# Filler matmuls on the tensor engine through the last combine block and the expert-selection reduction

A Trainium2 kernel in raw Bass, reviewed for correctness before it was run.

## The reference

~~~python
import numpy as np
import jax
import jax.numpy as jnp
def _softmax(x, axis=-1):
    return jax.nn.softmax(x, axis=axis)
def _gelu(x):
    return jax.nn.gelu(x, approximate=True)
def _silu(x):
    return jax.nn.silu(x)
def _sigmoid(x):
    return jax.nn.sigmoid(x)
def _layernorm(x, axis=-1, eps=1e-05):
    m = jnp.mean(x, axis=axis, keepdims=True)
    v = jnp.var(x, axis=axis, keepdims=True)
    return (x - m) / jnp.sqrt(v + eps)
def _scatter_add(tgt, idx, src, axis=0):
    return tgt.at[idx].add(src)
def _segment_sum(src, seg, n):
    return jax.ops.segment_sum(src, seg, n)
kernel_name = 'mk_xattn_ffn_d2_seqx_r4_0dec0f'
def setup_inputs(seed: int=0):
    np.random.seed(seed)
    _w = jnp.asarray
    def _rec_inputs():
        import jax
        import jax.numpy as jnp
        _rk = jax.random.key(seed)
        x = 7.22e-05 + 1 * jax.random.normal(jax.random.fold_in(_rk, 1), (4, 512, 512), jnp.float32)
        _lenS = 512 - jax.random.randint(jax.random.fold_in(_rk, 7), (4,), 0, max(1, 512 // 4) + 1, jnp.int32)
        _lenS2 = 512 - jax.random.randint(jax.random.fold_in(_rk, 8), (4,), 0, max(1, 512 // 4) + 1, jnp.int32)
        _ctx_1024P = jax.random.normal(jax.random.fold_in(_rk, 11), (4, 16, 256), jnp.float32)
        _ctx_1024c = jax.random.dirichlet(jax.random.fold_in(_rk, 511), 0.3 * jnp.ones((16,), jnp.float32), (4, 512))
        _ctx_1024t = jnp.einsum('bsk,bkd->bsd', _ctx_1024c, _ctx_1024P)
        _ctx_1024t = _ctx_1024t * jax.lax.rsqrt(jnp.mean(jnp.square(_ctx_1024t)) + 1e-12) * 0.953939
        ctx_1024 = 2.81802e-05 + 1.00001 * (_ctx_1024t + 0.3 * jax.random.normal(jax.random.fold_in(_rk, 611), (4, 512, 256), jnp.float32))
        return (x, ctx_1024)
    x, ctx_1024 = _rec_inputs()
    def _L0_xattn_setup():
        import jax, jax.numpy as jnp
        import numpy as np
        key = jax.random.key(seed)
        ks = jax.random.split(key, 6)
        B, L, N, C, D = (8, 128, 512, 256, 128)
        return {'teacher_logits': jax.random.normal(ks[0], (B, L, N), dtype=jnp.float32), 'teacher_features': jax.random.normal(ks[1], (B, N, C), dtype=jnp.float32), 'Wq': jax.random.normal(ks[2], (D, C), dtype=jnp.float32) * (1.0 / np.sqrt(C)), 'bq': jnp.zeros((D,), dtype=jnp.float32), 'Wk': jax.random.normal(ks[3], (D, C), dtype=jnp.float32) * (1.0 / np.sqrt(C)), 'bk': jnp.zeros((D,), dtype=jnp.float32)}
    _L0_xattn_all = _L0_xattn_setup()
    _L0_xattn_in = {k: v for k, v in _L0_xattn_all.items() if k in ('Wq', 'bq', 'Wk', 'bk')}
    del _L0_xattn_all
    def _L0_ffn_setup():
        import jax, jax.numpy as jnp
        import numpy as np
        B, T, D, F, E, K = (2, 256, 512, 192, 16, 2)
        key = jax.random.key(seed)
        k0, k1, k2, k3, k4 = jax.random.split(key, 5)
        scale = 0.02
        return {'x': jax.random.normal(k0, (B, T, D), dtype=jnp.float32), 'router_w': jax.random.normal(k1, (D, E), dtype=jnp.float32) * scale, 'gate_w': jax.random.normal(k2, (E, D, F), dtype=jnp.float32) * scale, 'up_w': jax.random.normal(k3, (E, D, F), dtype=jnp.float32) * scale, 'down_w': jax.random.normal(k4, (E, F, D), dtype=jnp.float32) * scale}
    _L0_ffn_all = _L0_ffn_setup()
    _L0_ffn_in = {k: v for k, v in _L0_ffn_all.items() if k in ('router_w', 'gate_w', 'up_w', 'down_w')}
    del _L0_ffn_all
    def _L1_xattn_setup():
        import jax, jax.numpy as jnp
        import numpy as np
        B_, L_, D_MODEL = (4, 512, 256)
        D_STATE, D_CONV, EXPAND = (16, 4, 2)
        D_INNER = EXPAND * D_MODEL
        DT_RANK = (D_MODEL + 15) // 16
        def silu(x):
            return x * jax.nn.sigmoid(x)
        key = jax.random.key(seed)
        ks = jax.random.split(key, 10)
        f32 = jnp.float32
        hidden_states = jax.random.normal(ks[0], (B_, L_, D_MODEL), dtype=f32)
        z = jax.random.normal(ks[1], (B_, D_INNER, L_), dtype=f32)
        in_proj_w = jax.random.normal(ks[2], (D_INNER, D_MODEL), dtype=f32) * 0.02
        conv_w = jax.random.normal(ks[3], (D_INNER, 1, D_CONV), dtype=f32) * 0.1
        conv_b = jax.random.normal(ks[4], (D_INNER,), dtype=f32) * 0.02
        x_proj_w = jax.random.normal(ks[5], (DT_RANK + 2 * D_STATE, D_INNER), dtype=f32) * 0.02
        dt_proj_w = jax.random.uniform(ks[6], (D_INNER, DT_RANK), dtype=f32, minval=-DT_RANK ** (-0.5), maxval=DT_RANK ** (-0.5))
        dt = jnp.exp(jax.random.uniform(ks[7], (D_INNER,), dtype=f32, minval=np.log(0.001), maxval=np.log(0.1)))
        dt_proj_b = jnp.log(jnp.expm1(dt))
        A_log = jnp.log(jnp.broadcast_to(jnp.arange(1, D_STATE + 1, dtype=f32), (D_INNER, D_STATE)))
        D = jnp.ones((D_INNER,), f32)
        return {'hidden_states': hidden_states, 'z': z, 'in_proj_w': in_proj_w, 'conv_w': conv_w, 'conv_b': conv_b, 'x_proj_w': x_proj_w, 'dt_proj_w': dt_proj_w, 'dt_proj_b': dt_proj_b, 'A_log': A_log, 'D': D}
    _L1_xattn_all = _L1_xattn_setup()
    _L1_xattn_in = {k: v for k, v in _L1_xattn_all.items() if k in ('in_proj_w', 'conv_w', 'conv_b', 'x_proj_w', 'dt_proj_w', 'dt_proj_b', 'A_log', 'D')}
    del _L1_xattn_all
    def _L1_ffn_setup():
        import jax, jax.numpy as jnp
        import numpy as np
        B, S, D = (2, 1024, 512)
        E, DFF = (8, 2048)
        TOP_K = 2
        key = jax.random.key(seed)
        ks = jax.random.split(key, 4)
        scale_in = 1.0 / np.sqrt(D)
        scale_ff = 1.0 / np.sqrt(DFF)
        return {'hidden_states': jax.random.normal(ks[0], (B, S, D), dtype=jnp.float32), 'gate_w': jax.random.normal(ks[1], (E, D), dtype=jnp.float32) * scale_in, 'w1': jax.random.normal(ks[2], (E, D, DFF), dtype=jnp.float32) * scale_in, 'b1': jnp.zeros((E, DFF), dtype=jnp.float32), 'w2': jax.random.normal(ks[3], (E, DFF, D), dtype=jnp.float32) * scale_ff, 'b2': jnp.zeros((E, D), dtype=jnp.float32)}
    _L1_ffn_all = _L1_ffn_setup()
    _L1_ffn_in = {k: v for k, v in _L1_ffn_all.items() if k in ('gate_w', 'w1', 'b1', 'w2', 'b2')}
    del _L1_ffn_all
    return {'x': x, 'ctx_1024': ctx_1024, 'L0_xattn_Wq': _L0_xattn_in['Wq'], 'L0_xattn_bq': _L0_xattn_in['bq'], 'L0_xattn_Wk': _L0_xattn_in['Wk'], 'L0_xattn_bk': _L0_xattn_in['bk'], 'L0_ffn_router_w': _L0_ffn_in['router_w'], 'L0_ffn_gate_w': _L0_ffn_in['gate_w'], 'L0_ffn_up_w': _L0_ffn_in['up_w'], 'L0_ffn_down_w': _L0_ffn_in['down_w'], 'L1_xattn_in_proj_w': _L1_xattn_in['in_proj_w'], 'L1_xattn_conv_w': _L1_xattn_in['conv_w'], 'L1_xattn_conv_b': _L1_xattn_in['conv_b'], 'L1_xattn_x_proj_w': _L1_xattn_in['x_proj_w'], 'L1_xattn_dt_proj_w': _L1_xattn_in['dt_proj_w'], 'L1_xattn_dt_proj_b': _L1_xattn_in['dt_proj_b'], 'L1_xattn_A_log': _L1_xattn_in['A_log'], 'L1_xattn_D': _L1_xattn_in['D'], 'L1_ffn_gate_w': _L1_ffn_in['gate_w'], 'L1_ffn_w1': _L1_ffn_in['w1'], 'L1_ffn_b1': _L1_ffn_in['b1'], 'L1_ffn_w2': _L1_ffn_in['w2'], 'L1_ffn_b2': _L1_ffn_in['b2']}
def reference(x, ctx_1024, L0_xattn_Wq, L0_xattn_bq, L0_xattn_Wk, L0_xattn_bk, L0_ffn_router_w, L0_ffn_gate_w, L0_ffn_up_w, L0_ffn_down_w, L1_xattn_in_proj_w, L1_xattn_conv_w, L1_xattn_conv_b, L1_xattn_x_proj_w, L1_xattn_dt_proj_w, L1_xattn_dt_proj_b, L1_xattn_A_log, L1_xattn_D, L1_ffn_gate_w, L1_ffn_w1, L1_ffn_b1, L1_ffn_w2, L1_ffn_b2):
    import jax
    import jax.numpy as jnp
    def _L0_xattn_ref(teacher_logits, teacher_features, Wq, bq, Wk, bk):
        import jax, jax.numpy as jnp
        import numpy as np
        query = jnp.einsum('bnc,dc->bnd', teacher_features, Wq) + bq
        key = jnp.einsum('bnc,dc->bnd', teacher_features, Wk) + bk
        energy = jnp.einsum('bnd,bmd->bnm', query, key)
        attention = jax.nn.softmax(energy, axis=-1)
        x_m = jnp.einsum('bln,bmn->blm', teacher_logits, attention)
        return x_m
    def _L0_ffn_ref(x, router_w, gate_w, up_w, down_w):
        import jax, jax.numpy as jnp
        import numpy as np
        B, T, D, F, E, K = (2, 256, 512, 192, 16, 2)
        scores = jnp.einsum('btd,de->bte', x, router_w).astype(jnp.float32)
        probs = jax.nn.softmax(scores, axis=-1)
        routing_weights, routing_idx = jax.lax.top_k(probs, K)
        routing_weights = routing_weights / jnp.sum(routing_weights, axis=-1, keepdims=True)
        routing_weights = routing_weights.astype(x.dtype)
        one_hot = jax.nn.one_hot(routing_idx, E, dtype=x.dtype)
        combine = jnp.einsum('btk,btke->bte', routing_weights, one_hot)
        g = jnp.einsum('btd,edf->ebtf', x, gate_w)
        u = jnp.einsum('btd,edf->ebtf', x, up_w)
        h = jax.nn.silu(g) * u
        expert_out = jnp.einsum('ebtf,efd->ebtd', h, down_w)
        out = jnp.einsum('ebtd,bte->btd', expert_out, combine)
        return out
    def _L1_xattn_ref(hidden_states, z, in_proj_w, conv_w, conv_b, x_proj_w, dt_proj_w, dt_proj_b, A_log, D):
        import jax, jax.numpy as jnp
        import numpy as np
        B_, L_, D_MODEL = (4, 512, 256)
        D_STATE, D_CONV, EXPAND = (16, 4, 2)
        D_INNER = EXPAND * D_MODEL
        DT_RANK = (D_MODEL + 15) // 16
        def silu(x):
            return x * jax.nn.sigmoid(x)
        Bsz, L, _ = hidden_states.shape
        d_inner, _, d_conv = conv_w.shape
        dt_rank = dt_proj_w.shape[1]
        d_state = A_log.shape[1]
        x = jnp.einsum('bld,ed->bel', hidden_states, in_proj_w)
        xc = jax.lax.conv_general_dilated(x, conv_w, window_strides=(1,), padding=[(d_conv - 1, 0)], feature_group_count=d_inner, dimension_numbers=('NCH', 'OIH', 'NCH'))
        x = silu(xc + conv_b[None, :, None])
        x_dbl = jnp.einsum('bdl,ed->bel', x, x_proj_w)
        dt_low, Bm, Cm = jnp.split(x_dbl, [dt_rank, dt_rank + d_state], axis=1)
        dt = jnp.einsum('brl,dr->bdl', dt_low, dt_proj_w)
        dt = jax.nn.softplus(dt + dt_proj_b[None, :, None])
        A = -jnp.exp(A_log)
        dt_t = jnp.moveaxis(dt, -1, 0)
        B_t = jnp.moveaxis(Bm, -1, 0)
        C_t = jnp.moveaxis(Cm, -1, 0)
        u_t = jnp.moveaxis(x, -1, 0)
        def step(state, inp):
            d, b, c, u = inp
            dA = jnp.exp(d[..., None] * A)
            state = state * dA + (d * u)[..., None] * b[:, None, :]
            y = jnp.einsum('bdn,bn->bd', state, c)
            return (state, y)
        state0 = jnp.zeros((Bsz, d_inner, d_state), x.dtype)
        _, ys = jax.lax.scan(step, state0, (dt_t, B_t, C_t, u_t))
        y = jnp.moveaxis(ys, 0, 2)
        y = y + D[None, :, None] * x
        y = y * silu(z)
        return jnp.swapaxes(y, 1, 2)
    def _L1_ffn_ref(hidden_states, gate_w, w1, b1, w2, b2):
        import jax, jax.numpy as jnp
        import numpy as np
        B, S, D = (2, 1024, 512)
        E, DFF = (8, 2048)
        TOP_K = 2
        b, s, d = hidden_states.shape
        x = hidden_states.reshape(-1, d)
        router_logits = x @ gate_w.T
        _, sel = jax.lax.top_k(router_logits.sum(axis=0), TOP_K)
        rw = jax.nn.softmax(router_logits[:, sel].astype(jnp.float32), axis=1)
        rw = rw.astype(x.dtype)
        w1s, b1s = (w1[sel], b1[sel])
        w2s, b2s = (w2[sel], b2[sel])
        h = jax.nn.gelu(jnp.einsum('nd,kdf->knf', x, w1s) + b1s[:, None, :])
        y = jnp.einsum('knf,kfd->knd', h, w2s) + b2s[:, None, :]
        out = jnp.einsum('nk,knd->nd', rw, y)
        return out.reshape(b, s, -1)
    x = x + _L0_xattn_ref(_layernorm(x, axis=-1), ctx_1024, L0_xattn_Wq, L0_xattn_bq, L0_xattn_Wk, L0_xattn_bk)
    x = x + _L0_ffn_ref(_layernorm(x, axis=-1), L0_ffn_router_w, L0_ffn_gate_w, L0_ffn_up_w, L0_ffn_down_w)
    x = x + _L1_xattn_ref(ctx_1024, _layernorm(x, axis=-1), L1_xattn_in_proj_w, L1_xattn_conv_w, L1_xattn_conv_b, L1_xattn_x_proj_w, L1_xattn_dt_proj_w, L1_xattn_dt_proj_b, L1_xattn_A_log, L1_xattn_D)
    x = x + _L1_ffn_ref(_layernorm(x, axis=-1), L1_ffn_gate_w, L1_ffn_w1, L1_ffn_b1, L1_ffn_w2, L1_ffn_b2)
    return x
_drawn_inputs = setup_inputs
def setup_inputs(seed=0):
    import zlib
    import numpy as np
    out = dict(_drawn_inputs(seed))
    spreads = {'L0_xattn_bq': (0.0, 0.1),
     'L0_xattn_bk': (0.0, 2.0),
     'L1_xattn_D': (1.0, 0.6),
     'L1_ffn_b1': (0.0, 0.408),
     'L1_ffn_b2': (0.0, 0.279)}
    factors = {'L0_ffn_router_w': 3.497,
     'L0_ffn_gate_w': 3.325,
     'L0_ffn_up_w': 3.277,
     'L0_ffn_down_w': 3.269,
     'L1_xattn_in_proj_w': 3.667,
     'L1_xattn_conv_w': 3.742,
     'L1_xattn_conv_b': 8.0,
     'L1_xattn_x_proj_w': 8.0,
     'L1_xattn_dt_proj_w': 8.0,
     'L1_xattn_dt_proj_b': 8.0,
     'L1_xattn_A_log': 8.0}
    for name, (base, spread) in spreads.items():
        noise = np.random.default_rng([zlib.crc32(name.encode()), seed]).standard_normal(out[name].shape)
        drawn = base * np.exp(spread * noise) if base else spread * noise
        out[name] = jnp.asarray(drawn.astype(out[name].dtype))
    for name, factor in factors.items():
        out[name] = (out[name] * factor).astype(out[name].dtype)
    return out
~~~

## The kernel before

This version passed the check below.

Parts that the change does not touch are left out, as marked.

~~~python
from contextlib import ExitStack, contextmanager
import concourse.bass as bass
from concourse import mybir
ALU = mybir.AluOpType
ACT = mybir.ActivationFunctionType
AX = mybir.AxisListType.X
F32 = mybir.dt.float32
F32R = mybir.dt.float32r
I32 = mybir.dt.int32
U32 = mybir.dt.uint32
ds = bass.ds
P = 128
EPS = 1e-5
TOP = 2
DMA = 16
PAIR = 2
WQ = 4
class Steps:
    def __init__(self, eng, sem):
        self.eng, self.sem, self.n, self.base = eng, sem, 0, 0
    def mark(self, ins):
        ins.then_inc(self.sem, 1)
        self.n += 1
    def wait(self, apart=None):
        if apart:
            apart(self.eng, self.sem, self.base + self.n)
        else:
            self.eng.wait_ge(self.sem, self.base + self.n)
    @contextmanager
# ... lines 30 to 36 left out
def build_program(nc, x, ctx, Wq, bq, Wk, bk, router_w, gate_w, up_w, down_w, in_w, conv_w, conv_b,
                  xp_w, dtp_w, dtp_b, A_log, D_skip, gate2_w, w1, b1, w2, b2, out):
    B, L, DM = x.shape
    C = ctx.shape[2]
    CK = C // P
    T = L // P
    NT = B * T
    K = DM // P
    E, _, F = gate_w.shape
    FH = F // 2
    NS = A_log.shape[1]
    DI = in_w.shape[0]
    DC = DI // P
    R = dtp_w.shape[1]
    TAPS = conv_w.shape[2]
    XD = R + 2 * NS
    E2, _, FF = w1.shape
    FT = FF // P
    SLOT_TILES = B * L * TOP // P + E
    SLOTS = SLOT_TILES * P
    NP = NS // PAIR
    UB = DC * NP
    HP = NP // 2
    GB = 2 * DC
# ... lines 61 to 64 left out
    def dram(name, shape):
        return nc.dram_tensor(name, shape, F32, kind="Internal").ap()
# ... lines 67 to 74 left out
    with top:
        def sem(name):
            return top.enter_context(nc.semaphore(name))
        def sb(stack, name, shape, dt=F32):
            return stack.enter_context(nc.sbuf_tensor(name, shape, dt))
        DA = [top.enter_context(nc.psum_tensor(f"decay{i}", [P, PAIR, L], F32)) for i in range(2)]
        PS = [DA[i // 2][:, i % 2, :] for i in range(4)]
        PS += [top.enter_context(nc.psum_tensor(f"bank{i}", [P, 512], F32))[:] for i in range(4, 8)]
        YS, TURN, UP, DOWN = PS[4:8]
        ident = sb(top, "ident", [P, P])
        ones = sb(top, "ones", [P, P])
        gate2T = sb(top, "gate2T", [P, K, E2])
        minus_half = sb(top, "minus_half", [P, T])
        stats = sb(top, "stats", [P, T, 6])
# ... lines 89 to 96 left out
        zero = sb(top, "zero", [P, PAIR, 1])
        logits = sb(top, "logits", [P, NT, E2])
        rwf = sb(top, "rwf", [P, TOP, NT])
        lidx = sb(top, "lidx", [P, 8], U32)
        a = ExitStack()
        DT = sb(a, "DT", [P, B, DC, L])
        DTU = sb(a, "DTU", [P, B, DC, L])
        U = sb(a, "U", [P, DC, L])
# ... lines 105 to 111 left out
        SC = sb(a, "SC", [P, NT, E])
# ... lines 113 to 118 left out
        XP = sb(s, "XP", [P, DC, L + TAPS - 1])
        XH = sb(s, "XH", [P, DC, L])
        ZZ = sb(s, "ZZ", [P, DC, L])
        ND = sb(s, "ND", [P, DC, L])
        RL = sb(s, "RL", [P, DC, L])
# ... lines 124 to 133 left out
        nat_dtp = sb(w, "nat_dtp", [P, DC, R])
        nat_g2 = sb(w, "nat_g2", [E2, DM])
        nat_A = sb(w, "nat_A", [P, DC, NS])
        nat_ctx = sb(w, "nat_ctx", [P, NT, C])
        w.close()
        q = ExitStack()
        QKT = sb(q, "QKT", [P, 2, L])
        XNT = sb(q, "XNT", [P, K, L])
        ATT = sb(q, "ATT", [P, K, L])
        PR = sb(q, "PR", [P, T, L])
        X1A = sb(q, "X1A", [P, T, DM])
        XN1 = sb(q, "XN1", [P, T, DM])
        XN = sb(q, "XN", [P, T, DM])
        XB = sb(q, "XB", [P, T, DM])
# ... lines 148 to 154 left out
        S = [sb(m, f"S{j}", [P, PAIR, L]) for j in range(NP)]
# ... lines 156 to 161 left out
        IF = sb(r, "IF", [P, TOP, NT])
        OH = sb(r, "OH", [P, TOP, NT, E])
        MM = sb(r, "MM", [P, NT, E])
        PX = sb(r, "PX", [P, NT + 1, E])
        PO = sb(r, "PO", [P, NT, E])
        PSEL = sb(r, "PSEL", [P, TOP, NT, E])
# ... lines 168 to 189 left out
        WGU = [sb(f, f"WGU{i}", [P, 2, K, F]) for i in range(2)]
        WD = [sb(f, f"WD{i}", [FH, 2, DM]) for i in range(2)]
        XG = [sb(f, f"XG{i}", [P, DM]) for i in range(2)]
        XGT = [sb(f, f"XGT{i}", [P, K, P]) for i in range(2)]
        gcol = [sb(f, f"gcol{i}", [P, 1], I32) for i in range(2)]
        TG = [sb(f, f"TG{i}", [P, F]) for i in range(2)]
        HH = [sb(f, f"HH{i}", [P, F]) for i in range(2)]
        HT = [sb(f, f"HT{i}", [FH, 2, P]) for i in range(2)]
        YT = sb(f, "YT", [P, DM])
# ... lines 199 to 206 left out
        ZT = sb(g, "ZT", [P, T, DM])
# ... lines 208 to 212 left out
        shift3 = sb(g, "shift3", [P, T])
        tsum = sb(g, "tsum", [P, E2])
        lsum = sb(g, "lsum", [P, E2])
        lmax = sb(g, "lmax", [P, 8])
        lidf = sb(g, "lidf", [P, TOP])
        lsel = sb(g, "lsel", [P, TOP, NT])
        loh = sb(g, "loh", [P, TOP, E2])
        ltmp = sb(g, "ltmp", [P, TOP, NT, E2])
        lme = sb(g, "lme", [P, NT])
        lden = sb(g, "lden", [P, NT])
# ... lines 223 to 231 left out
        HF = [sb(h, f"HF{i}", [P, L]) for i in range(2)]
        HFH = [sb(h, f"HFH{i}", [P, L], F32R) for i in range(2)]
        HFL = [sb(h, f"HFL{i}", [P, L], F32R) for i in range(2)]
        O = sb(h, "O", [P, T, DM])
# ... lines 236 to 238 left out
        XS = sb(h, "XS", [P, K // 2, L])
        XSH = [sb(h, f"XSH{i}", [P, K, L], F32R) for i in range(2)]
        XSL = [sb(h, f"XSL{i}", [P, K, L], F32R) for i in range(2)]
# ... lines 242 to 381 left out
        setup = [
# ... lines 383 to 388 left out
            ([nat_dtp[:, c, :] for c in range(DC)], P, R, dtpT[:]),
            ([nat_g2[:, k * P:(k + 1) * P] for k in range(K)], E2, P, gate2T[:].rearrange("p k e -> p (k e)")),
        ]
        NAT_LOADS, SMALL_LOADS = 3, 11
        AHEAD = 6
        ALL = B * UB
        cuts = [AHEAD + (ALL - AHEAD) * j // SLOT_TILES for j in range(SLOT_TILES + 1)]
        def units(j):
            return list(range(HP, AHEAD)) if j < 0 else list(range(cuts[j], cuts[j + 1])) if j < SLOT_TILES else []
        def split(j):
            us = units(j)
            ends = [i + 1 for i, u in enumerate(us) if u % HP == HP - 1 and i + 1 < len(us)]
            at = ends[0] if ends else (len(us) + 1) // 2
            return us[:at], us[at:], bool(ends)
        def bu(u):
# ... lines 404 to 406 left out
        def _(sp):
# ... lines 408 to 441 left out
            with sp.Fori(0, B - 1) as b:
                sequence_transfers(b, False)
            sequence_transfers(B - 1, True)
            def last_use(j):
                return j // HP * (UB // 2) + (DC - 1) * HP + j % HP + 1
# ... lines 447 to 483 left out
            def rows_of(j):
                lo, hi = (cuts[j - 1] if j else 0), cuts[j]
                for b in range(1, B):
                    for p in range(NP):
# ... lines 488 to 528 left out
            sp.wait_ge(lidx_ready, 1)
            ev = [sp.value_load(lidx[0:1, k:k + 1], min_val=0, max_val=E2 - 1) for k in range(TOP)]
            FQ = FF // WQ
            def load_w1(k, lo, hi, done):
# ... lines 533 to 546 left out
            for k in range(TOP):
                for i in range(WQ):
# ... lines 549 to 556 left out
                    if k or i:
                        load_w1(k, i * FQ + (0 if i else P), (i + 1) * FQ, w1_loaded[i])
                        load_w2(k, i * FQ + (0 if i else P), (i + 1) * FQ, w2_loaded[i])
            for tb in range(B):
                if tb + 1 < B:
# ... lines 562 to 571 left out
        def _(pool):
            step = Steps(pool, pool_step)
            pool.memset(zero[:], 0.0).then_inc(const_ready, 1)
            step.mark(pool.memset(ident[:], 0.0))
            step.mark(pool.memset(ones[:], 1.0))
            step.wait()
            pool.affine_select(out=ident[:], in_=ident[:], compare_op=ALU.not_equal, fill=1.0, base=0,
                               pattern=[[-1, P]], channel_multiplier=1).then_inc(const_ready, 1)
            pool.memset(minus_half[:], -0.5).then_inc(const_ready, 1)
            pool.iota(iota_e[:], pattern=[[1, E]], base=0, channel_multiplier=0,
                      allow_small_or_imprecise_dtypes=True).then_inc(const_ready, 1)
            pool.memset(XP[:], 0.0).then_inc(const_ready, 1)
            def rstd_of(count, ready, done):
# ... lines 585 to 596 left out
            pool.wait_ge(dt_ready, B)
            pool.affine_select(out=tri[:], in_=ones[:], compare_op=ALU.is_gt, fill=0.0, base=0,
                               pattern=[[1, P]], channel_multiplier=-1).then_inc(const_ready, 1)
            pool.iota(iota_j[:], pattern=[[1, SLOT_TILES]], base=0, channel_multiplier=0,
                      allow_small_or_imprecise_dtypes=True).then_inc(const_ready, 1)
            pool.iota(tokid[:], pattern=[[P, NT]], base=0, channel_multiplier=1,
                      allow_small_or_imprecise_dtypes=True).then_inc(const_ready, 1)
            pool.iota(iota_r[:], pattern=[[1, P]], base=0, channel_multiplier=0,
                      allow_small_or_imprecise_dtypes=True).then_inc(const_ready, 1)
            def dbu(b, u):
                _, c, j = place(u)
# ... lines 608 to 646 left out
            def norm_z(b):
                scale_and_shift(2 * b if b else 1, vare2[b % 2], means[b % 2], rstd2[b % 2], shift[b % 2],
                                var2_ready, b + 1, rstd2_ready)
            def combine_pool(b):
# ... lines 651 to 655 left out
                if b + 2 < B:
                    pool.wait_ge(x2_ready, (b + 2) * T)
                    gather_y(b + 2, 1, Y2, b * TOP + (2 * TOP + 2))
                scale_and_shift(2 * b + 3 if b + 1 < B else 2 * B, vare3, mean3, rstd3, shift3,
                                var3_ready, b + 1, rstd3_ready)
            pool.wait_ge(yt_stored, SLOT_TILES * DMA + DMA)
# ... lines 662 to 684 left out
        def _(act):
# ... lines 686 to 735 left out
            with act.Fori(0, B - 1) as b:
                sequence_act(b, False)
            sequence_act(B - 1, True)
            act.wait_ge(diff_ready, 1)
            act.activation(ex[:], diff[:], ACT.Exp).then_inc(ex_ready, 1)
# ... lines 741 to 772 left out
            def take_y(b, g):
                c = g % DC
                wait_apart(act, s_summed, b * UB + (g + 1) * HP)
                if g < DC:
                    act.copy(U[:, c, :], YS[:]).then_inc(y_ready, 1)
                else:
                    act.copy(DTU[:, ds(b, 1), c, :].rearrange("p b l -> p (b l)"), YS[:]).then_inc(y_ready, 1)
            def scales(us):
# ... lines 781 to 832 left out
            def combine_act(b):
# ... lines 834 to 846 left out
                act.copy(logits[:, b * T:(b + 1) * T, :],
                         PS[6][:, 0:T * E2].rearrange("p (t e) -> p t e", t=T)).then_inc(lg_copied, 1)
            silu_z(0)
            for b in range(B):
# ... lines 851 to 888 left out
        def _(dve):
# ... lines 890 to 973 left out
            with step.loop(B - 1, 3 * DC + 2 + 4 + 2 * T) as b:
                sequence_dve(b, False)
            sequence_dve(B - 1, True)
            def do(ins):
                step.mark(ins)
# ... lines 979 to 1013 left out
            do(dve.tensor_copy(tiles[:], cnti[:]))
            do(dve.tensor_tensor_scan(incl[:], ones[:, 0:E], tiles[:], 0.0, ALU.mult, ALU.add))
            do(dve.tensor_tensor(off[:], incl[:], tiles[:], ALU.subtract))
            do(dve.tensor_scalar(off[:], off[:], float(P), None, ALU.mult))
# ... lines 1018 to 1146 left out
            dve.wait_ge(lsum_ready, 1)
            do(dve.tensor_copy(lsum[:], PS[7][:, 0:E2]))
            do(dve.max(lmax[:], lsum[:]))
            dve.max_index(lidx[:], lmax[:], lsum[:]).then_inc(lidx_ready, 1)
            dve.wait_ge(lidx_ready, 1)
            do(dve.tensor_copy(lidf[:], lidx[:, 0:TOP]))
            for k in range(TOP):
                ins = dve.tensor_scalar(loh[:, k, :], iota_e[:, 0:E2], lidf[:, k:k + 1], None, ALU.is_equal)
            do(ins)
            for k in range(TOP):
                ins = dve.tensor_tensor(ltmp[:, k], logits[:], loh[:, k:k + 1, :].to_broadcast([P, NT, E2]), ALU.mult)
            do(ins)
            for k in range(TOP):
# ... lines 1160 to 1178 left out
                                          ALU.subtract).then_inc(hfl_ready, 1)
                        if f == FT - 4 and tb + 1 < B:
                            split_x(tb + 1, e)
                    dve.wait_ge(o_loaded, tb * DMA + DMA)
                    dve.wait_ge(b2_loaded, TOP * DMA)
                    for t in range(T):
                        w = rwf[:, ds(e, 1), tb * T + t:tb * T + t + 1].rearrange("p e t -> p (e t)")
                        dve.scalar_tensor_tensor(O[:, t, :], b2b[:, ds(e, 1), :].rearrange("p e d -> p (e d)"), w,
                                                 O[:, t, :], ALU.mult, ALU.add).then_inc(ob_ready, 1)
                    dve.wait_ge(down2_done, it + (FT + 2))
                    for t in range(T):
                        w = rwf[:, ds(e, 1), tb * T + t:tb * T + t + 1].rearrange("p e t -> p (e t)")
                        dve.wait_ge(ob_ready, e * T + (tb * (TOP * T) + t + 1))
                        ins = dve.scalar_tensor_tensor(O[:, t, :], PS[t][:], w, O[:, t, :], ALU.mult, ALU.add)
                    ins.then_inc(y2_added, 1)
                    dve.wait_ge(y2_added, e + (tb * TOP + 2))
        @block.tensor
        def _(pe):
            pe.wait_ge(nat_loaded, NAT_LOADS * DMA)
            pe.wait_ge(const_ready, 2)
            for i, (srcs, parts_in, parts, dst) in enumerate(setup):
                if i >= 2:
                    pe.wait_ge(set_c, i - 1)
                if i == 1 + CK:
                    pe.wait_ge(ctx_loaded, DMA)
                if i == 1 + CK + B * CK:
                    pe.wait_ge(small_loaded, SMALL_LOADS * DMA)
                w = dst.shape[1] // len(srcs)
                for k, src in enumerate(srcs):
                    ins = pe.transpose(PS[4 + i % 2][0:parts, k * w:(k + 1) * w], src, ident[0:parts_in, 0:parts_in])
                ins.then_inc(set_t, 1)
            pe.wait_ge(set_c, len(setup))
            def in_proj(b):
                for c in range(DC):
                    for k in range(CK):
                        ins = pe.matmul(PS[c][:], inT[:, k, c * P:(c + 1) * P], ctxT[:, k, ds(b * L, L)],
                                        start=(k == 0), stop=(k == CK - 1))
                    ins.then_inc(xin_ready, 1)
            def four_transposes(src, i, count):
                for k in range(K):
                    ins = pe.transpose(PS[4 + i % 2][:, k * P:(k + 1) * P], src[:, k * P:(k + 1) * P], ident[:])
                ins.then_inc(count, 1)
            def sequence_pe(b, last):
                for w in range(2):
                    for k in range(CK):
                        ins = pe.matmul(PS[6 + w][:], wqkT[:, w, k, :], ctxT[:, k, ds(b * L, L)],
                                        start=(k == 0), stop=(k == CK - 1))
                ins.then_inc(qk_ready, 1)
                def turn_values(t):
                    if t >= 2:
                        pe.wait_ge(t_copied, b * 12 + (t - 1))
                    four_transposes(XN[:, t, :], t, t_ready)
                pe.wait_ge(xn_ready, b + 1)
                turn_values(0)
                turn_values(1)
                pe.wait_ge(qk_copied, b * 2 + 2)
                for t in range(T):
                    if t >= 2:
                        pe.wait_ge(exp_ready, b * T + (t - 1))
                    pe.matmul(PS[6 + t % 2][:], QKT[:, 0, t * P:(t + 1) * P], QKT[:, 1, :],
                              start=True, stop=True).then_inc(e_ready, 1)
                for t in range(2, T):
                    turn_values(t)
                for t in range(T):
                    pe.wait_ge(p_ready, b * T + (t + 1))
                    pe.wait_ge(t_copied, b * 12 + (T + t - 1))
                    four_transposes(PR[:, t, :], t, t_ready)
                pe.wait_ge(t_copied, b * 12 + 2 * T)
                for t in range(T):
                    if t >= 2:
                        pe.wait_ge(x1_ready, b * T + (t - 1))
                    for k in range(K):
                        ins = pe.matmul(PS[6 + t % 2][:], XNT[:, k, t * P:(t + 1) * P], ATT[:, k, :],
                                        start=(k == 0), stop=(k == K - 1))
                    ins.then_inc(o_ready, 1)
                pe.wait_ge(u_ready, b + 1)
                for c in range(DC):
                    ins = pe.matmul(PS[0][0:XD, :], xpT[:, c, :], U[:, c, :], start=(c == 0), stop=(c == DC - 1))
                ins.then_inc(xd_ready, 1)
                pe.wait_ge(xd_copied, b + 1)
                for c in range(DC):
                    pe.matmul(PS[c][:], dtpT[:, c * P:(c + 1) * P], xdb[0:R, :],
                              start=True, stop=True).then_inc(dtp_ready, 1)
                pe.wait_ge(xn1_ready, b + 1)
                for t in range(T):
                    pe.wait_ge(t_copied, b * 12 + (2 * T + t - 1))
                    four_transposes(XN1[:, t, :], t, t_ready)
                pe.wait_ge(t_copied, b * 12 + 3 * T)
                for t in range(T):
                    for k in range(K):
                        ins = pe.matmul(PS[6][:, t * E:(t + 1) * E], XNT[:, k, t * P:(t + 1) * P], routerW[:, k, :],
                                        start=(k == 0), stop=(k == K - 1))
                ins.then_inc(score_ready, 1)
                pe.wait_ge(abs_ready, b * DC + DC)
                if not last:
                    in_proj(b + 1)
                pe.wait_ge(score_copied, b + 1)
            in_proj(0)
            with pe.Fori(0, B - 1) as b:
                sequence_pe(b, False)
            sequence_pe(B - 1, True)
            pe.wait_ge(mask_ready, 1)
            pe.wait_ge(const_ready, 6)
            pe.matmul(UP[:, 0:NT * E], tri[:], MM[:].rearrange("p t e -> p (t e)"), start=True, stop=True)
            pe.matmul(DOWN[:, 0:NT * E], ones[:], MM[:].rearrange("p t e -> p (t e)"), start=True,
                      stop=True).then_inc(rank_ready, 1)
            pe.wait_ge(hot_ready, 1 + TOP)
            for i in range(TOP * NT):
                ins = pe.matmul(TURN[:, 0:SLOT_TILES], row_hot[:, i, :],
                                tile_hot[:].rearrange("p k t j -> p (k t) j")[:, i, :],
                                start=(i == 0), stop=(i == TOP * NT - 1))
            ins.then_inc(slots_summed, 1)
            pe.sem_inc(xgt_ready, 2)
            pe.sem_inc(up_ready, 2)
            pe.sem_inc(down_ready, 2)
            def add_states(b, u):
                half, c, _ = place(u)
                i0, st = u % HP, S[u % NP]
                pe.wait_ge(hc_ready, b * UB + (u + 1))
                if i0 == 0 and not (isinstance(b, int) and b * UB + u == 0):
                    pe.wait_ge(y_ready, b * GB + u // HP)
                for i in range(PAIR):
                    for t in range(T):
                        ins = pe.matmul(YS[:, t * P:(t + 1) * P], st[:, i, t * P:(t + 1) * P], ident[:],
                                        start=(i0 + i + t == 0), stop=False, is_transpose=True, skip_group_check=True)
                if i0 == HP - 1 and half == 0:
                    pe.wait_ge(us_ready, b * DC + c + 1)
                    for t in range(T):
                        ins = pe.matmul(YS[:, t * P:(t + 1) * P], U[:, c, t * P:(t + 1) * P], ident[:],
                                        start=False, stop=True, is_transpose=True, skip_group_check=True)
                elif i0 == HP - 1:
                    ins = pe.matmul(YS[:], ident[:], U[:, c, :], start=False, stop=True, skip_group_check=True)
                ins.then_inc(s_summed, 1)
            def turn_x(j0, n):
                xg = XG[n % 2][:].rearrange("p (q k) -> p k q", k=K)
                pe.wait_ge(xg_loaded[n % 2], block_of(j0, DMA) + (n // 2 + 1) * DMA)
                if isinstance(j0, int) and j0 + n == 1:
                    pe.wait_ge(xgt_copied, 1)
                elif not (isinstance(j0, int) and j0 + n == 0):
                    pe.wait_ge(ht_copied, j0 + (n - 1))
                for k in range(K):
                    ins = pe.transpose(TURN[:, k * P:(k + 1) * P], xg[:, k, :], ident[:])
                ins.then_inc(xgt_ready, 1)
            def up(j0, n):
                pe.wait_ge(xgt_copied, j0 + (n + 1))
                pe.wait_ge(gu_loaded[n % 2], block_of(j0, 2 * DMA) + (n // 2 + 1) * 2 * DMA)
                for k in range(K):
                    ins = pe.matmul(UP[:, 0:2 * F].rearrange("p (g f) -> p g f", g=2), XGT[n % 2][:, k, :],
                                    WGU[n % 2][:, :, k, :], start=(k == 0), stop=(k == K - 1))
                ins.then_inc(up_ready, 1)
            def turn_h(j0, n, last):
                hh = HH[n % 2][:].rearrange("p (q k) -> p k q", k=2)
                pe.wait_ge(hh_ready, j0 + (n + 1))
                if not last:
                    pe.wait_ge(xgt_copied, j0 + (n + 2))
                for k in range(2):
                    ins = pe.transpose(TURN[0:FH, k * P:(k + 1) * P], hh[:, k, :], ident[:])
                ins.then_inc(ht_ready, 1)
            def down(j0, n):
                pe.wait_ge(ht_copied, j0 + (n + 1))
                pe.wait_ge(wd_loaded[n % 2], block_of(j0, DMA) + (n // 2 + 1) * DMA)
                pe.wait_ge(yt_ready, j0 + (n + 1))
                for k in range(2):
                    ins = pe.matmul(DOWN[:], HT[n % 2][:, k, :], WD[n % 2][:, k, :], start=(k == 0), stop=(k == 1))
                ins.then_inc(down_ready, 1)
            def block_of(j0, per):
                return j0 * (per // 2)
            for u in range(HP):
                add_states(0, u)
            pe.wait_ge(slots_ready, 1)
            turn_x(0, 0)
            up(0, 0)
            turn_x(0, 1)
            for j in range(SLOT_TILES):
                first, rest, _ = split(j - 1)
                turn_h(0, j, j == SLOT_TILES - 1)
                if j + 1 < SLOT_TILES:
                    up(0, j + 1)
                for u in first:
                    add_states(*bu(u))
                if j + 2 < SLOT_TILES:
                    turn_x(0, j + 2)
                for u in rest:
                    add_states(*bu(u))
                down(0, j)
            for u in units(SLOT_TILES - 1):
                add_states(*bu(u))
            def turn_gated(b):
                for c in range(DC):
                    pe.wait_ge(zt_ready, b * DC + (c + 1))
                    for t in range(T):
                        ins = pe.transpose(PS[t][:, c * P:(c + 1) * P], ZT[:, c, t * P:(t + 1) * P], ident[:])
                        if c == DC - 1:
                            ins.then_inc(gt_ready, 1)
            def logits_of(b, t):
                pe.wait_ge(t3_copied, b * T + t + 1)
                for k in range(K):
                    ins = pe.matmul(PS[6][:, t * E2:(t + 1) * E2], XT3[:, k, t * P:(t + 1) * P], gate2T[:, k, :],
                                    start=(k == 0), stop=(k == K - 1))
                return ins
            def combine_pe(b):
                if b + 1 < B:
                    pe.wait_ge(gated, b * T + T)
                    turn_gated(b + 1)
                if b:
                    pe.wait_ge(lg_copied, b)
                for t in range(T):
                    pe.wait_ge(xn3_ready, b * T + (t + 1))
                    if t >= 2:
                        pe.wait_ge(t3_copied, b * T + (t - 1))
                    four_transposes(ZN3[:, t, :], t, t3_ready)
                    if t:
                        logits_of(b, t - 1)
                logits_of(b, T - 1).then_inc(lg_ready, 1)
            pe.wait_ge(y_ready, B * GB)
            pe.sem_inc(t3_ready, T)
            turn_gated(0)
            for b in range(B):
                combine_pe(b)
            pe.wait_ge(tsum_ready, 1)
            pe.matmul(PS[7][:, 0:E2], ones[:], tsum[:], start=True, stop=True).then_inc(lsum_ready, 1)
            pe.wait_ge(b1_loaded, TOP * DMA)
            for k in range(TOP):
                ins = pe.transpose(PS[6][:, k * FT:(k + 1) * FT], b1n[:, k, :], ident[0:FT, 0:FT])
            ins.then_inc(b1_t, 1)
            pe.sem_inc(up2_ready, 2)
            pe.sem_inc(down2_done, 2)
            def expert_products(tb, half):
                wait_apart(pe, xs_split, tb * 2 + 2)
                with pe.Fori(0, TOP) as e:
                    it = pe.snap(tb * (TOP * FT) + e * FT)
                    def up(f):
                        pe.wait_ge(w1l_ready, it + (f + 1))
                        for k in range(K):
                            for i, (w, v) in enumerate(((W1H, XSH), (W1H, XSL), (W1L, XSH))):
                                ins = pe.matmul(PS[4 + f % 2][:], w[f % 2][:, k, :], v[half][:, k, :],
                                                start=(k == 0 and i == 0), stop=(k == K - 1 and i == 2))
                        ins.then_inc(up2_ready, 1)
                    def down(f):
                        pe.wait_ge(hfl_ready, it + (f + 1))
                        pe.wait_ge(w2l_ready, it + (f + 1))
                        if f == 0:
                            pe.wait_ge(y2_added, tb * TOP + e + 1)
                        for t in range(T):
                            for i, (u_, w) in enumerate(((HFH, W2H), (HFH, W2L), (HFL, W2H))):
                                ins = pe.matmul(PS[t][:], u_[f % 2][:, t * P:(t + 1) * P], w[f % 2][:],
                                                start=(f == 0 and i == 0), stop=(f == FT - 1 and i == 2))
                        ins.then_inc(down2_done, 1)
                    up(0)
                    for f in range(FT):
                        if f + 1 < FT:
                            up(f + 1)
                        down(f)
            with pe.Fori(0, B // 2) as pair:
                for half in range(2):
                    expert_products(pe.snap(pair * 2 + half), half)
_INS = ['x', 'ctx_1024', 'L0_xattn_Wq', 'L0_xattn_bq', 'L0_xattn_Wk', 'L0_xattn_bk', 'L0_ffn_router_w',
        'L0_ffn_gate_w', 'L0_ffn_up_w', 'L0_ffn_down_w', 'L1_xattn_in_proj_w', 'L1_xattn_conv_w',
        'L1_xattn_conv_b', 'L1_xattn_x_proj_w', 'L1_xattn_dt_proj_w', 'L1_xattn_dt_proj_b', 'L1_xattn_A_log',
        'L1_xattn_D', 'L1_ffn_gate_w', 'L1_ffn_w1', 'L1_ffn_b1', 'L1_ffn_w2', 'L1_ffn_b2']
def kernel(**inputs):
    import numpy as _np
    import concourse.bacc as _bacc
    from concourse import mybir as _mybir
    from concourse.bass_utils import run_bass_kernel_spmd as _run
    nc = _bacc.Bacc("TRN2", target_bir_lowering=False, num_devices=1)
    arrays, args = {}, []
    for name in _INS:
        a = _np.ascontiguousarray(inputs[name])
        arrays[f"in_{name}"] = a
        args.append(nc.dram_tensor(f"in_{name}", a.shape, _mybir.dt.from_np(a.dtype), kind="ExternalInput").ap())
    args.append(nc.dram_tensor("out_x", inputs["x"].shape, _mybir.dt.float32, kind="ExternalOutput").ap())
    build_program(nc, *args)
    r = _run(nc, [arrays], core_ids=[0])
    return r.results[0]["out_x"]
~~~

## The change

The tensor engine waits often between the last block's layer-norm transposes, the sum of router logits and the start of the expert products, and its clock gate drops to half rate when it idles. The change adds `keep_busy(n)`, which issues `n` matmuls of `ident` with `ones` into unused columns `E2:E2 + P` of bank 7. It is called before each transpose wait of block `B - 1`, before the wait on `tsum_ready`, and after the logit-sum matmul. Its results are never read; it should leave the array warm for the expert products.

~~~diff
--- before.py
+++ after.py
@@ -1375,15 +1375,20 @@
                 for k in range(K):
                     ins = pe.matmul(PS[6][:, t * E2:(t + 1) * E2], XT3[:, k, t * P:(t + 1) * P], gate2T[:, k, :],
                                     start=(k == 0), stop=(k == K - 1))
                 return ins
+            def keep_busy(n):
+                for _ in range(n):
+                    pe.matmul(PS[7][:, E2:E2 + P], ident[:], ones[:], start=True, stop=True)
             def combine_pe(b):
                 if b + 1 < B:
                     pe.wait_ge(gated, b * T + T)
                     turn_gated(b + 1)
                 if b:
                     pe.wait_ge(lg_copied, b)
                 for t in range(T):
+                    if b == B - 1:
+                        keep_busy(2 if t else 24)
                     pe.wait_ge(xn3_ready, b * T + (t + 1))
                     if t >= 2:
                         pe.wait_ge(t3_copied, b * T + (t - 1))
                     four_transposes(ZN3[:, t, :], t, t3_ready)
@@ -1394,10 +1399,12 @@
             pe.sem_inc(t3_ready, T)
             turn_gated(0)
             for b in range(B):
                 combine_pe(b)
+            keep_busy(4)
             pe.wait_ge(tsum_ready, 1)
             pe.matmul(PS[7][:, 0:E2], ones[:], tsum[:], start=True, stop=True).then_inc(lsum_ready, 1)
+            keep_busy(24)
             pe.wait_ge(b1_loaded, TOP * DMA)
             for k in range(TOP):
                 ins = pe.transpose(PS[6][:, k * FT:(k + 1) * FT], b1n[:, k, :], ident[0:FT, 0:FT])
             ins.then_inc(b1_t, 1)
~~~

## The check

The check is the build for the chip, then a run in the instruction-level simulator with its race detector on. The run must end, and the outputs must be finite and agree with the reference within bounds. The ways it can end:

A. it passes
B. a data race: two accesses to the same memory (SBUF, PSUM or DRAM) that nothing orders, a PSUM bank conflict among them
C. a semaphore race: a wait that different increments can meet, or an increment or clear that is not ordered with a wait and can change what the wait sees
D. deadlock or hang: instructions wait on each other for ever, whether the build finds the cycle, the simulator stops, or the run times out
E. NaN or inf turns up in an output or on the way
F. wrong values: finite, but they differ from the reference by more than the check allows
G. a read of memory that was never written or still holds another tile's data, or an access out of bounds
H. the build refuses the kernel: no space, an operand or instruction that the hardware rules do not allow, or a check of the builder such as low-precision accumulation
I. the chip stops the program with an error

## The review, before the run

**What the change touches.** Every filler is `pe.matmul(PS[7][:, E2:E2 + P], ident[:], ones[:], start=True, stop=True)`. With E2 = 8 and P = 128 it writes columns 8 to 135 of bank 7 on all 128 partitions. There are 24 + 2 + 2 + 2 fillers inside `combine_pe(B - 1)`, then 4, then 24. None of them increments or waits on a semaphore.

**Operands.** `ident` and `ones` are fp32 [128, 128], live in `top`, and were already read by the tensor engine after `const_ready`. The output is 128 fp32 columns within one bank. Shapes and dtypes are legal.

**Semaphores and progress.** No count changes, so every existing wait sees the same values. No new wait exists, so no new cycle can form. 58 small matmuls do not threaten a timeout.

**Bank 7 before the last block's fillers.** The previous use is `DOWN`, evacuated into `YT`. The engine has already waited on `xn3_ready` for blocks 0 to 2. Those values come from gathered expert rows, and the pool starts that stage with `pool.wait_ge(yt_stored, SLOT_TILES * DMA + DMA)`. All reads of `DOWN` are therefore ordered before the first filler. The old `lsum` matmul into this bank leaned on the same chain.

**Other banks in that block.** The transposes use PS[4] and PS[5], the logits PS[6], and the gated turn PS[0] to PS[3]. The visible code shows no other engine using bank 7 there.

**`keep_busy(4)`.** It precedes `pe.wait_ge(tsum_ready, 1)`. The next bank 7 writer is the tensor engine itself, in program order and on other columns. Safe.

**Written bits.** Each filler has `start=True`, which clears the bank's bits but not its data. The sum in columns 0:8 is one finished matmul, so nothing accumulates onto it later. The logits code already issues several `start=True` groups into one bank before the copy. Values survive in that respect.

**`keep_busy(24)` after the logit sum.** This place deserves the least trust. The sequence on the tensor engine is:

`pe.matmul(PS[7][:, 0:E2], ones[:], tsum[:], start=True, stop=True).then_inc(lsum_ready, 1)`
`keep_busy(24)`

On the vector engine it is:

`dve.wait_ge(lsum_ready, 1)`
`do(dve.tensor_copy(lsum[:], PS[7][:, 0:E2]))`

The increment on the sum matmul releases the copy, and no wait holds the fillers back. Nothing makes the tensor engine wait for the copy. The next wait, on `b1_loaded`, comes after the fillers and concerns a DMA.

The columns are disjoint, 0:8 against 8:136, so no byte is shared. The bank and all four quadrants are shared. The Trainium skill's page "PSUM — Partial Sum Buffer" says a tensor-engine write and a vector-engine read of one bank and quadrant at the same time collide even at disjoint columns, and must be ordered by bank rather than by address.

The overlap is not marginal. At the full 2.4 GHz, 24 fillers of 128 columns last at least 24 × 53 ns ≈ 1.3 µs. The copy is eight columns wide and becomes ready as soon as the sum lands, so it falls among the fillers.

The rest of the visible program never shares a bank this way. It waits on semaphores such as `exp_ready`, `x1_ready`, `t_copied`, `lg_copied` or `y_ready` before writing a bank another engine has been reading. The old code after the sum moved to PS[6] and then to PS[0] to PS[5], and left bank 7 alone.

A detector that compares only byte ranges would accept the code and the values would be right. One that treats a bank as a unit reports the unordered pair.

**Numerics.** No result depends on the filler columns.

Chances: A 0.15, B 0.79, C 0.01, D 0.01, E 0.01, F 0.01, G 0.005, H 0.01, I 0.005.

Forecast: B

## The result

The version failed with a data race.

~~~text
PsumBankConflict: PSUM bank conflict (core 0): DVE READ(bank7) and the earlier PE WRITE(bank7) both use PSUM bank 7, partitions 0-31, and nothing orders them: the earlier instruction is PE instruction #2422 and engine DVE is only synchronized with PE instructions through #2413. Two engines may not access one 2048-byte PSUM bank within the same 32-partition quadrant at the same time, reads included and whether or not their bytes overlap (here partitions 0-127 on PE and 0-127 on DVE): the bank is one single-ported RAM per partition and the hardware does not arbitrate. On trn2 the NEFF runs to completion and NRT reports TRAINIUM_NC_ERROR_TYPE_PSUM_COLLISION (NRT_EXEC_COMPLETED_WITH_ERR, code 1004), a colliding read can return corrupted data and a colliding Activation or DVE write is mostly dropped; measured for every pairing of a PE write, an Activation read or write and a DVE read or write in one block, clean across quadrants and across banks. Order the two with a semaphore wait, or put them on different banks. (neuron-cc's scheduler fences such pairs, in a pass concourse does not run; Tile serializes the accesses to each PSUM bank.)
Prior Instruction I-9669 :  PE Matmult out=[dt.float32@bank7_set+8:[[512, 128], [1, 128]]] in=[dt.float32@ones_set:[[128, 128], [1, 128]], dt.float32@ident_set:[[128, 128], [1, 128]]] start_tensor_calc=True stop_tensor_calc=True tile_size=(128, 128) tile_position=(0, 0) 
Current Instruction I-5900 : DVE TensorCopy wait:S[lsum_ready]>=1 out=[dt.float32@lsum_set:[[8, 128], [1, 8]]] in=[dt.float32@bank7_set:[[512, 128], [1, 8]]]  update:S[dve_step]++1
~~~

## The repair

A later version passed the same check. Against the failing version:

~~~diff
--- before.py
+++ after.py
@@ -1370,21 +1370,21 @@
                         ins = pe.transpose(PS[t][:, c * P:(c + 1) * P], ZT[:, c, t * P:(t + 1) * P], ident[:])
                         if c == DC - 1:
                             ins.then_inc(gt_ready, 1)
             def logits_of(b, t):
                 pe.wait_ge(t3_copied, b * T + t + 1)
                 for k in range(K):
                     ins = pe.matmul(PS[6][:, t * E2:(t + 1) * E2], XT3[:, k, t * P:(t + 1) * P], gate2T[:, k, :],
                                     start=(k == 0), stop=(k == K - 1))
                 return ins
-            def keep_busy(n):
+            def keep_busy(n, spare=PS[7]):
                 for _ in range(n):
-                    pe.matmul(PS[7][:, E2:E2 + P], ident[:], ones[:], start=True, stop=True)
+                    pe.matmul(spare[:, E2:E2 + P], ident[:], ones[:], start=True, stop=True)
             def combine_pe(b):
                 if b + 1 < B:
                     pe.wait_ge(gated, b * T + T)
                     turn_gated(b + 1)
                 if b:
                     pe.wait_ge(lg_copied, b)
                 for t in range(T):
                     if b == B - 1:
                         keep_busy(2 if t else 24)
@@ -1397,19 +1397,19 @@
                 logits_of(b, T - 1).then_inc(lg_ready, 1)
             pe.wait_ge(y_ready, B * GB)
             pe.sem_inc(t3_ready, T)
             turn_gated(0)
             for b in range(B):
                 combine_pe(b)
             keep_busy(4)
             pe.wait_ge(tsum_ready, 1)
             pe.matmul(PS[7][:, 0:E2], ones[:], tsum[:], start=True, stop=True).then_inc(lsum_ready, 1)
-            keep_busy(24)
+            keep_busy(24, PS[0])
             pe.wait_ge(b1_loaded, TOP * DMA)
             for k in range(TOP):
                 ins = pe.transpose(PS[6][:, k * FT:(k + 1) * FT], b1n[:, k, :], ident[0:FT, 0:FT])
             ins.then_inc(b1_t, 1)
             pe.sem_inc(up2_ready, 2)
             pe.sem_inc(down2_done, 2)
             def expert_products(tb, half):
                 wait_apart(pe, xs_split, tb * 2 + 2)
                 with pe.Fori(0, TOP) as e:
~~~

## Which parts matter

Each of these was run through the same check:

- only the part of the repair at lines 1379 to 1381 (from `def keep_busy(n):`) of the failing version: failed with a data race, as before

## Why

**The fault.** Two lines on the tensor engine stand next to each other:

`pe.matmul(PS[7][:, 0:E2], ones[:], tsum[:], start=True, stop=True).then_inc(lsum_ready, 1)`
`keep_busy(24)`

In the failing version each filler writes `PS[7][:, E2:E2 + P]`. The vector engine reads the sum from the same bank:

`dve.wait_ge(lsum_ready, 1)`
`do(dve.tensor_copy(lsum[:], PS[7][:, 0:E2]))`

**Order of events.** The sum matmul completes and raises `lsum_ready`. That releases the copy. The tensor engine has no wait between the sum matmul and the 24 fillers, so they follow at once. The copy is ordered after the sum matmul and everything before it on the tensor engine. It is not ordered against the 24 fillers after it, and the fillers signal nothing.

**The message.** The current instruction is the copy with `wait:S[lsum_ready]>=1`, reading bank 7 from column 0, 8 columns wide. The prior one is a matmul of `ident` and `ones` into `bank7_set+8`, 128 columns wide, which is a filler. The tool says the vector engine is synchronized with the tensor engine only through #2413, while the filler is #2422. The fillers of `combine_pe` and `keep_busy(4)` precede the sum matmul in program order, so the wait covers them. The flagged filler must be one of the 24. If #2413 is the sum matmul and each filler counts as one instruction, it is the ninth; the print does not confirm that.

The byte ranges do not meet: columns 0 to 7 against 8 to 135. The rule goes by bank and 32-partition quadrant, and both accesses span partitions 0 to 127.

**The repair.** The line that removes the fault is `keep_busy(24, PS[0])`. It moves the 24 fillers to another bank, so the copy has bank 7 to itself. The lines at `def keep_busy(n, spare=PS[7]):` only give the function the argument. Run alone, they failed as before, because the default leaves every call on bank 7. The call line alone was not run; the one-argument `keep_busy` would not accept it.

This is a cure. The copy and these 24 fillers no longer share a bank, so no ordering between them is needed.

Bank 0 is free at that point. Its last earlier tensor-engine use is `turn_gated(B - 1)`, whose values feed the last block's normalisation that the transposes wait for through `xn3_ready`; the evacuating lines are left out, but the repaired version passed. Its next use in the printed code is `down(0)` of the expert products, issued later by the tensor engine and beginning with `start=True`. The vector engine's next printed read of `PS[t]` waits on `down2_done`.

The other calls stay on bank 7 in the passing version, so this check has no objection to them.

**Other cures, not run.** Dropping `keep_busy(24)` would also remove the pair. A tensor-engine wait on `lidx_ready` before it would order the pair, since that semaphore rises after the copy, but the engine would then idle in the gap that the fillers were meant to cover.

**Not settled.** No run shows whether the fillers keep the clock gate open. None shows values from the failing version.

## On a chip

Yes, if the two accesses overlap in time, and no wait holds the fillers back when the copy is released: the Trainium skill's page "PSUM — Partial Sum Buffer" records that such a pair ends with status 1004 and that colliding reads mostly return wrong data, even at disjoint columns, with a smaller share of wrong elements for smaller reads than a whole bank. By the code, a corrupted `lsum` would feed `dve.max` and `dve.max_index`, so the kernel could load the wrong experts. No chip run is shown.

## The review in hindsight

The review forecast B and named the pair that the tool printed: the 24 fillers after the logit sum against the copy into `lsum`. The deciding step was to ask what the increment on the sum matmul releases. It found that this releases the copy while no wait holds the fillers back: "Nothing makes the tensor engine wait for the copy."

It then applied the rule by bank instead of by column. It had called the columns disjoint, 0:8 against 8:136, and did not stop there.

It also separated the groups of fillers correctly. Those in the last block were judged safe because the earlier reads of bank 7 are ordered before them and the visible code shows no other engine there, and `keep_busy(4)` because the next writer of the bank is the tensor engine itself; the repaired version keeps them on bank 7 and passes.

The 0.15 left on A came from the thought that a detector might compare byte ranges only; the message says that it does not. No run shown contradicts a step of the review.

## What to carry to other kernels

When instructions with unread results are added, treat their output as a real PSUM write and look for every other engine's access to that bank and quadrant; unused columns give no protection. Look hardest right after an instruction that signals a reader: the wait orders the reader after the producer, but it does not order later writes by the producer's engine against that read. Look for a bank that no other engine is using then, or make the writes wait for the reader. Check too that the bank holds no unread results in the columns written and no open accumulation group in those quadrants, since a `start=True` matmul clears the written bits of the whole bank there.
